# A change to a kernel

A Trainium2 kernel in raw Bass. Each change is traced through the code before it is run; then its result is given, and at the end why.

## The inputs

The reference program's inputs, by name, type and shape:

~~~text
x: float32 [64, 64, 256]
ctx_512: float32 [64, 64, 64]
L0_attn_Wq: float32 [16, 256, 16]
L0_attn_bq: float32 [16, 16]
L0_attn_Wk: float32 [4, 256, 16]
L0_attn_bk: float32 [4, 16]
L0_attn_Wv: float32 [4, 256, 16]
L0_attn_bv: float32 [4, 16]
L0_xattn_Wc: float32 [256, 256]
L0_xattn_bc: float32 [256]
L0_ffn_gate_weight: float32 [64, 256]
L0_ffn_Wg: float32 [64, 176, 256]
L0_ffn_Wu: float32 [64, 176, 256]
L0_ffn_Wd: float32 [64, 256, 176]
L0_ffn_Sg: float32 [352, 256]
L0_ffn_Su: float32 [352, 256]
L0_ffn_Sd: float32 [256, 352]
~~~

## The kernel

This version passes the check below. Parts that the changes do not touch are left out, as marked.

~~~python
import concourse.bass as bass
from concourse import mybir
from contextlib import ExitStack
F32 = mybir.dt.float32
BF16 = mybir.dt.bfloat16
I32 = mybir.dt.int32
U32 = mybir.dt.uint32
ALU = mybir.AluOpType
ACT = mybir.ActivationFunctionType
AX = mybir.AxisListType
B, S, E = 64, 64, 256
H, G, D = 16, 4, 16
NT = B * S // 128
GT = 4
NG = NT // GT
GB = 2 * GT
TOK = 128 * GT
HH = H // 2
HQ = H // 4
ZROW = (B * S + 96) * E // (128 * NG)
NZ = 262
FIRST, LAST = -12, 2 * NT + 10
# ... lines 23 to 27 left out
NE, M = 64, 176
MA = 112
MB = M - MA
MS = 352
NGRP, TOPG, TOPK = 8, 3, 6
# ... lines 33 to 38 stand in the diff
    return value if isinstance(value, int) else eng.to_reg(value)
def first(i):
    return isinstance(i, int) and i == 0
# ... lines 42 to 52 left out
class Ring:
# ... lines 54 to 56 left out
    def bank(self, name):
        return self.at[name] % NR
    def filled(self, name):
        return self.at[name] + 1
# ... lines 61 to 70 left out
def key_rows(g):
    h = (g - NG) // (NG // 2)
    return slice(NE * h, NE * (h + 1))
# ... lines 74 to 79 stand in the diff
def is_self(g):
    return 0 <= g < NG
def is_cross(g):
    return NG <= g < 2 * NG
def crossed(m):
    return NT <= m < 2 * NT
def routed(g):
    return NG <= g < 2 * NG
def ring_uses():
    uses = []
    for m in range(FIRST, LAST):
        if crossed(m - 2):
            uses.append((("OT", m - 2), "act"))
        if 0 <= m < 2 * NT:
# ... lines 94 to 125 left out
def attention_phase(nc, ctx, mem, w):
    def sem(name):
        return ctx.enter_context(nc.semaphore(f"a_{name}"))
    X, ident, ident_bf, mask, half_pow, zeros = (mem[k] for k in ("X", "ident", "ident_bf", "mask", "half_pow", "zeros"))
    xh, xhT, qT, kT, kbd, vT, vbd, ET, E_, mx, mv, st, rstd, nmr, rc, att, oT = (
# ... lines 131 to 138 stand in the diff
    s_mv = sem("ln_meanvar")
    s_ve = sem("ln_vareps")
    s_pw = sem("ln_power")
    s_rs = sem("ln_rstd")
    s_xh = sem("ln_out")
    s_fill = sem("ring_filled")
    s_act = sem("ring_act")
    s_dve = sem("ring_dve")
# ... lines 147 to 173 left out
    s_ex = sem("logit_exp")
    s_sm = sem("softmax_step")
    s_g8 = sem("groups_sorted")
# ... lines 177 to 182 stand in the diff
    ring = Ring(ring_uses())
    KDMA = 16 * H
    def bank(name):
        return banks[ring.bank(name)]
    def saved(name):
        who, count = ring.saved(name)
        return saver[who], count
    def emptied(name):
        who, count = ring.emptied(name)
        return saver[who], count
    with nc.Block() as block:
        @block.sync
        def _(sp):
            def block_keys(g):
# ... lines 197 to 202 left out
                for c in range(1 if g == 0 else 2):
                    for h in range(HH):
                        src = 16 * (2 * c + h // HQ)
                        sp.dma_start(kbd[g % 2][D * h:D * (h + 1), c, :, h % HQ, :],
                                     kT[src:src + D, :].rearrange("p (b k) -> p b k", k=S)).then_inc(s_kbd, 16)
# ... lines 208 to 223 left out
            rows = w["rows"][0:NT * 128, :].rearrange("(g t p) e -> g p t e", p=128, t=GT)
# ... lines 225 to 258 left out
        def _(pe):
# ... lines 260 to 277 left out
            def keys(g):
# ... lines 279 to 299 left out
            def scores(m):
# ... lines 301 to 307 left out
                for c in range(2):
                    if not cross:
                        for r, b in ((0, 0), (1, 0), (0, 1), (1, 1)):
                            rows = slice(64 * r, 64 * (r + 1))
                            nc.tensor.matmul(Sc[m % 2][64 * b:64 * (b + 1), r, 256 * c:256 * (c + 1)],
                                             ident_bf[rows, rows], mask[rows, :], start=True, stop=False)
                    for r, b in ((0, 0), (1, 0), (0, 1), (1, 1)):
                        rows = slice(64 * r, 64 * (r + 1))
# ... lines 316 to 354 left out
            def wc(m):
# ... lines 356 to 360 left out
                last.then_inc(s_fill, 1)
            def xn_t(g):
                for c in range(2):
                    out = empty_bank((f"XN{c}", g))
                    for t in range(GT):
                        if c == 0:
                            pe.wait_ge(s_xn, GT * (g - NG) + t + 1)
                        last = nc.tensor.transpose(out[:, 128 * t:128 * (t + 1)],
                                                   xhT[:, g % 2, t // 2, 256 * (t % 2) + 128 * c:256 * (t % 2) + 128 * (c + 1)],
                                                   ident[:])
                    last.then_inc(s_fill, 1)
            def logits(g):
                out = empty_bank(("LP", g))
                pe.wait_ge(*saved(("XN1", g)))
                for c in range(2):
                    last = nc.tensor.matmul(out[0:NE, :], gate[:, c, :], xnT[:, c, TOK * (g - NG):TOK * (g - NG + 1)],
                                            start=c == 0, stop=c == 1)
                last.then_inc(s_fill, 1)
            def logits_t(g):
                out = empty_bank(("LT", g))
                pe.wait_ge(*saved(("LP", g)))
                for t in range(GT):
                    last = nc.tensor.transpose(out[:, NE * t:NE * (t + 1)], logT[:, 128 * t:128 * (t + 1)],
                                               ident[0:NE, 0:NE])
# ... lines 385 to 393 stand in the diff
                if 0 <= m - 1 < 2 * NT:
                    pv(m - 1)
                if 0 <= m + 1 < 2 * NT:
# ... lines 397 to 399 left out
                if 0 <= m < 2 * NT:
# ... lines 401 to 432 left out
        def _(act):
# ... lines 434 to 439 left out
            def xt(g, v):
                name = (f"XT{v}", g)
                act.wait_ge(s_fill, ring.filled(name))
                src = bank(name)[:].rearrange("p (t c q) -> p c t q", t=2, c=2)
# ... lines 444 to 451 left out
            def keys(g):
# ... lines 453 to 456 left out
                src = bank(name)
# ... lines 458 to 462 left out
                else:
# ... lines 464 to 467 left out
                    src = src[64:128, :].rearrange("p (b k) -> p b k", k=S)
# ... lines 469 to 477 left out
            def values(g):
# ... lines 479 to 484 left out
                for h in range(2):
                    rows = slice(64 * h, 64 * (h + 1))
# ... lines 487 to 493 left out
            def probs(m):
                if m >= 2:
                    act.wait_ge(s_pv, m - 1)
                for v in range(2):
                    name = (f"TP{v}", m)
                    act.wait_ge(s_fill, ring.filled(name))
                    nc.scalar.copy(ET[:, m % 2, 4 * v:4 * v + 4].rearrange("p j q -> p (j q)"),
                                   bank(name)[:]).then_inc(s_act, 1)
            def route_norm(g):
                act.wait_ge(s_rrs, g - NG + 1)
                if g >= NG + 2:
                    act.wait_ge(s_row[g % 2], 16 * ((g - NG) // 2))
                    act.wait_ge(s_fill, ring.filled(("XN1", g - 2)))
                else:
                    act.wait_ge(s_fill, ring.filled(("Q1", g - 2 if g - 2 < NG else NG - 1)))
                for t in range(GT):
                    nc.scalar.activation(xhT[:, g % 2, t // 2, 256 * (t % 2):256 * (t % 2 + 1)],
                                         X[:, GT * (g - NG) + t, :], ACT.Identity,
                                         bias=rnmr[:, g % 2, t:t + 1], scale=rrstd[:, g % 2, t:t + 1]).then_inc(s_xn, 1)
            def xn_t(g):
                for c in range(2):
                    name = (f"XN{c}", g)
                    act.wait_ge(s_fill, ring.filled(name))
                    nc.scalar.copy(xnT[:, c, TOK * (g - NG):TOK * (g - NG + 1)], bank(name)[:]).then_inc(s_act, 1)
            def logits(g):
                name = ("LP", g)
                act.wait_ge(s_fill, ring.filled(name))
                if g >= NG + 1:
                    act.wait_ge(s_fill, ring.filled(("LT", g - 1)))
                nc.scalar.copy(logT[:], bank(name)[0:NE, :]).then_inc(s_act, 1)
            def logit_exp(g):
                act.wait_ge(*saved(("LT", g)))
                nc.scalar.activation(lg[:], lg[:], ACT.Exp).then_inc(s_ex, 1)
# ... lines 527 to 533 stand in the diff
            def first_keys():
                act.wait_ge(s_k, 1)
                for h in range(HH):
                    src = 16 * (2 + h // HQ)
                    act.dma_start(kbd[0][D * h:D * (h + 1), 1, :, h % HQ, :],
                                  kT[src:src + D, :].rearrange("p (b k) -> p b k", k=S)).then_inc(s_kbd, 16)
# ... lines 540 to 542 left out
            for m in range(FIRST, LAST):
                if crossed(m - 2):
                    out_t(m - 2)
                if 0 <= m < 2 * NT:
# ... lines 547 to 595 left out
        def _(dve):
# ... lines 597 to 609 left out
            def shift(m):
                dve.wait_ge(s_sc, m + 1)
                sc = Sc[m % 2][:].rearrange("p r (h k) -> p (r h) k", k=S)
# ... lines 613 to 657 left out
            def groups(g):
# ... lines 659 to 663 left out
                nc.vector.reduce_max(gs[:], lg[:].rearrange("p t (g e) -> p (t g) e", e=NE // NGRP),
                                     AX.X).then_inc(s_sm, 1)
                dve.wait_ge(s_sm, 3 * i + 1)
                nc.vector.reciprocal(r4[:], r4[:]).then_inc(s_sm, 1)
                dve.wait_ge(s_sm, 3 * i + 3)
                for t in range(GT):
                    nc.vector.max(g8[:, t, :], gs[:, NGRP * t:NGRP * (t + 1)]).then_inc(s_g8, 1)
            def groups_kept(g):
                i = g - NG
                dve.wait_ge(s_g8, 5 * i + 4)
                nc.vector.memset(g8[:, :, TOPG:8], -1.0).then_inc(s_g8, 1)
                dve.wait_ge(s_g8, 5 * i + 5)
                for t in range(GT):
                    nc.vector.match_replace(gs2[:, NGRP * t:NGRP * (t + 1)], g8[:, t, :],
                                            gs[:, NGRP * t:NGRP * (t + 1)], -1.0).then_inc(s_gm, 1)
                dve.wait_ge(s_gm, 5 * i + 4)
                nc.vector.tensor_scalar(gm[:], gs2[:], 0.0, None, ALU.is_lt).then_inc(s_gm, 1)
            def experts(g):
                i = g - NG
                dve.wait_ge(s_kept, i + 1)
                for t in range(GT):
                    nc.vector.max(t8[:, t, :], tmp[:, t, :]).then_inc(s_t8, 1)
                dve.wait_ge(s_t8, 5 * i + 4)
                nc.vector.memset(t8[:, :, TOPK:8], -1.0).then_inc(s_t8, 1)
                dve.wait_ge(s_t8, 5 * i + 5)
                for t in range(GT):
                    nc.vector.match_replace(tmp2[:, t, :], t8[:, t, :], tmp[:, t, :], -1.0).then_inc(s_te, 1)
                dve.wait_ge(s_te, 5 * i + 4)
                if i >= 2:
                    dve.wait_ge(s_fill, ring.filled(("WP", g - 2)))
# ... lines 694 to 705 stand in the diff
                    output(m - 1)
                if 0 <= m + 1 < 2 * NT:
                    shift(m + 1)
# ... lines 709 to 734 left out
        def _(pool):
# ... lines 736 to 770 left out
            def weigh(g):
                i = g - NG
                pool.wait_ge(s_scaled, i + 1)
                pool.wait_ge(s_te, 5 * (i + 1))
                if i >= 2:
                    pool.wait_ge(s_wst[g % 2], 16 * (i // 2))
                nc.gpsimd.tensor_tensor(wa[:, g % 2, :, weight_rows(g)], sc[:], wa[:, g % 2, :, key_rows(g)],
                                        ALU.mult).then_inc(s_wa, 1)
            def residual(m):
                pool.wait_ge(s_att, m + 1)
                nc.gpsimd.tensor_tensor(X[:, m, :], X[:, m, :], att[:, m % 2, :], ALU.add).then_inc(s_res, 1)
            def bias(g):
# ... lines 783 to 786 left out
                nc.gpsimd.tensor_tensor(X[:, GT * i:GT * (i + 1), :], X[:, GT * i:GT * (i + 1), :],
                                        w["bc_sb"][:].unsqueeze(1).to_broadcast([128, GT, E]),
                                        ALU.add).then_inc(s_b, 1)
            def values(g):
# ... lines 791 to 793 left out
                for h in range(2):
                    nc.gpsimd.tensor_scalar(vbd[:, g % 2, :, :, h, 0:D],
                                            w["ctx2"][:, i % 2].rearrange("p b (g d) -> p b g d", d=D),
                                            mem["halfmask"][:, h:h + 1], None, ALU.mult).then_inc(s_vb, 1)
            nc.gpsimd.memset(kbd[1][:], 0.0).then_inc(s_clr, 1)
            pool.wait_ge(s_clr, 1)
            nc.gpsimd.memset(vbd[:], 0.0).then_inc(s_clr, 1)
            pool.wait_ge(s_clr, 2)
# ... lines 802 to 808 stand in the diff
                    deviation((m + 6) // 4)
                if m % 4 == 1 and is_cross((m + 3) // 4):
# ... lines 811 to 819 left out
                if 0 <= m - 1 < NT:
                    residual(m - 1)
GE = 5
def late_pieces():
    out = []
    for g in range(GE, NG):
        out += [("U", g, u) for u in range(6)] + [("D", g, t) for t in range(GT)]
    return out
# ... lines 828 to 839 stand in the diff
    MC = [(0, 128), (128, 128), (256, MS - 256)]
    XP, GP, DP = P[0:2], P[2:4], P[4:6]
# ... lines 842 to 850 left out
    s_slot = sem("slots")
    s_up = sem("up")
    s_sil = sem("silu")
    s_hid = sem("hidden")
# ... lines 855 to 857 left out
    s_top = sem("top")
    s_cut = sem("cut")
# ... lines 860 to 865 stand in the diff
    s_list = sem("tokens_ready")
    s_over = sem("over")
# ... lines 868 to 871 left out
    s_g = [sem(f"gathered{j}") for j in range(EB)]
# ... lines 873 to 881 left out
    s_l = [sem(f"last_stored{j}") for j in range(EB)]
# ... lines 883 to 888 left out
    with nc.Block() as block:
        @block.sync
        def _(sp):
            def down_weights(e):
                for u, (m0, m) in enumerate(((0, MA), (MA, MB))):
                    sp.dma_start(wd[0:m, e % EB, E * u:E * (u + 1)], w["wd"][e, m0:m0 + m]).then_inc(s_w[e % EB], 16)
# ... lines 895 to 915 left out
        def _(pe):
# ... lines 917 to 961 left out
            def gate_up(e):
                j = e % EB
                pe.wait_ge(s_w[j], 48 * (e // EB + 1))
# ... lines 965 to 973 left out
            def expert_down(e):
                j = e % EB
# ... lines 976 to 983 left out
            early_up(0)
            for g in range(1, GE):
# ... lines 986 to 992 stand in the diff
                late(k)
            for e in range(NE + 2):
# ... lines 995 to 1003 left out
        def _(act):
            def gate(g):
                for c, (m0, m) in enumerate(MC):
# ... lines 1007 to 1009 left out
                    nc.scalar.activation(sg[0:m, c, :], P[2 * c][0:m, :], ACT.Silu).then_inc(s_sil, 1)
                    act.wait_ge(s_up, 6 * g + 2 * c + 2)
                    nc.scalar.copy(su[0:m, c, :], P[2 * c + 1][0:m, :]).then_inc(s_sil, 1)
            def save_down(g):
                for b in range(2):
# ... lines 1015 to 1017 left out
                    nc.scalar.copy(sh[:, 2 * b:2 * b + 2, :].rearrange("p t e -> p (t e)"), P[6 + b][:]).then_inc(s_sh, 1)
# ... lines 1019 to 1053 left out
        def _(pool):
            def hidden(g):
                for c, (m0, m) in enumerate(MC):
                    pool.wait_ge(s_sil, 6 * g + 2 * c + 2)
                    if g >= 1:
                        pool.wait_ge(s_dn, 2 * g)
                    nc.gpsimd.tensor_tensor(hT[0:m, c, :], sg[0:m, c, :], su[0:m, c, :], ALU.mult).then_inc(s_hid, 1)
            def add(g):
# ... lines 1062 to 1067 stand in the diff
                    pool.wait_ge(s_x, e - EB + 1)
                    pool.wait_ge(s_wc, e - EB + 1)
                pool.indirect_dma_start(xg[:, j, :], None, w["rows"],
                                        bass.IndirectOffsetOnAxis(ap=tokens[:, e:e + 1], axis=0)).then_inc(s_g[j], 16)
            def scatter(e):
                pool.wait_ge(s_o, e + 1)
                if e >= 2:
                    pool.wait_ge(s_s[e % 2], 16 * (e // 2))
# ... lines 1076 to 1082 stand in the diff
            nc.gpsimd.memset(lastrow[:], 0.0).then_inc(s_one, 1)
            pool.wait_ge(s_one, 3)
            for m, fill in ((own, 0.0), (lastone, 1.0), (lastrow, float(NT * 128 + CAP - 1))):
                nc.gpsimd.affine_select(out=m[:], in_=m[:], compare_op=ALU.not_equal, fill=fill, base=-(CAP - 1),
                                        pattern=[[0, 1]], channel_multiplier=1).then_inc(s_one, 1)
            hidden(0)
# ... lines 1089 to 1095 stand in the diff
            for e in range(EB):
                gather(e)
            add(GE - 1)
            pool.wait_ge(s_list, 2)
            for e in range(NE):
                if e >= 3:
                    scatter(e - 3)
                if e + EB < NE:
                    gather(e + EB)
# ... lines 1105 to 1109 left out
        def _(dve):
            def late_drain(k):
                kind, g, n = LATE[k]
                out = P[6 + k % 2]
                if kind == "U" and n % 2 == 1:
                    c, m = n // 2, MC[n // 2][1]
                    dve.wait_ge(s_late, k + 1)
                    dve.wait_ge(s_lsil, 3 * (g - GE) + c + 1)
                    nc.vector.tensor_tensor(hT[0:m, c, :], sg[0:m, c, :], out[0:m, :], ALU.mult).then_inc(s_lhid, 1)
                elif kind == "D":
                    x = X[:, GT * g + n, :]
                    dve.wait_ge(s_late, k + 1)
                    nc.vector.tensor_tensor(x, out[:, 0:E], x, ALU.add).then_inc(s_ladd, 1)
            def weights(e):
                j = e % EB
                dve.wait_ge(s_g[j], 16 * (e // EB + 1))
                nc.vector.tensor_scalar(wcol[:, j:j + 1], xg[:, j, E + e:E + e + 1], own[:], lastone[:],
                                        ALU.mult, ALU.add).then_inc(s_wc, 1)
            def hidden(e):
                dve.wait_ge(s_esil, e + 1)
                if e >= 2:
                    dve.wait_ge(s_d, e - 1)
                nc.vector.tensor_tensor(hid[0:MA, e % 2, 0, :], sil[0:MA, e % 2, 0:CAP],
                                        GP[e % 2][0:MA, 2 * CAP:3 * CAP], ALU.mult)
                nc.vector.tensor_tensor(hid[0:MB, e % 2, 1, :], sil[0:MB, e % 2, CAP:2 * CAP],
                                        GP[e % 2][MB:2 * MB, CAP:2 * CAP], ALU.mult).then_inc(s_h, 1)
            def weigh(e):
                j = e % EB
                dve.wait_ge(s_d, e + 1)
                dve.wait_ge(s_wc, e + 1)
                if e >= EB:
                    dve.wait_ge(s_s[e % 2], 16 * ((e - EB) // 2 + 1))
# ... lines 1142 to 1160 stand in the diff
                    dve.wait_ge(s_mcut, r)
                nc.vector.max(top[NE:128, 8 * r:8 * r + 8], both[NE:128, :]).then_inc(s_merge, 1)
                dve.wait_ge(s_merge, r + 3)
                nc.vector.match_replace(both[NE:128, :], top[NE:128, 8 * r:8 * r + 8], both[NE:128, :],
# ... lines 1165 to 1189 stand in the diff
            dve.wait_ge(s_one, 6)
# ... lines 1191 to 1201 stand in the diff
                if e < NE:
                    weights(e)
                if 0 <= e - 1 < NE:
                    hidden(e - 1)
# ... lines 1206 to 1209 left out
def final_phase(nc, ctx, mem, w):
    def sem(name):
        return ctx.enter_context(nc.semaphore(f"f_{name}"))
    X, wt, lastsb, y0, y1 = (mem[k] for k in ("X", "wt", "lastsb", "y0", "y1"))
# ... lines 1214 to 1223 left out
    with nc.Block() as block:
# ... lines 1225 to 1238 left out
        def _(pe):
            pe.wait_ge(s_last, 32)
            for b in range(2 * NG):
                if b >= 8:
                    pe.wait_ge(s_xo, b - 7)
                for t in range(2):
                    at = 256 * (b % NG) + 128 * t
                    rows = weight_rows(NG + b // 2)
# ... lines 1247 to 1250 left out
        def _(pool):
            for g in range(NG):
                rows = slice(GT * g, GT * (g + 1))
# ... lines 1254 to 1256 left out
        def _(dve):
            def over(b):
                dve.wait_ge(s_ov, b + 1)
                xt = X[:, 2 * b:2 * b + 2, :]
                nc.vector.tensor_tensor(xt, P[b % 8][:].rearrange("p (t e) -> p t e", e=E), xt, ALU.add).then_inc(s_xo, 1)
            for b in range(4):
                over(b)
            for g in range(NG):
# ... lines 1265 to 1269 left out
                rows = slice(GT * g, GT * (g + 1))
                nc.vector.tensor_tensor(X[:, rows, :], X[:, rows, :], y0[:, rows, :], ALU.add).then_inc(s_x, 1)
def decoder_layer(nc, x, ctx_rows, wq, bq, wk, bk, wv, bv, wc, bc, gate, sgu, sd, wgu, wd, out):
    ctx = ExitStack()
    with ctx:
        def sb(name, shape, dt=F32):
            return stack[-1].enter_context(nc.sbuf_tensor(name, shape, dt))
        def pb(name, shape, dt=F32):
            return stack[-1].enter_context(nc.psum_tensor(name, shape, dt))
        stack = [ctx]
        rows_d = nc.dram_tensor("rows_d", (NT * 128 + CAP, E + NE), F32, kind="Internal").ap()
        sums_d = [nc.dram_tensor(f"sum{k}_d", (NT * 128 + CAP, E), F32, kind="Internal").ap() for k in range(2)]
        lasts_d = nc.dram_tensor("lasts_d", (NE, E), F32, kind="Internal").ap()
        mem = {}
        mem["X"] = sb("X", [128, NT, E])
        mem["ident"] = sb("ident", [128, 128])
        mem["half_pow"] = sb("half_pow", [128, GT])
        mem["mv"] = sb("mv", [128, GT, 2])
        mem["st"] = sb("st", [128, GT, 6])
# ... lines 1289 to 1302 stand in the diff
                            ("wa", [128, 2, GT, 2 * NE]), ("rmv", [128, 2, GT, 2]), ("rst", [128, GT, 6]),
                            ("rrstd", [128, 2, GT]), ("rnmr", [128, 2, GT])):
            mem[name] = sb(name, shape)
# ... lines 1306 to 1314 left out
        mem["xhT"] = sb("xhT", [128, 2, 2, TOK])
        mem["qT"] = sb("qT", [128, 2, 2, TOK])
        mem["kT"] = sb("kT", [64, TOK])
# ... lines 1318 to 1321 left out
        mem["E"] = sb("E", [128, 2, H * S])
# ... lines 1323 to 1338 left out
        s_const = ctx.enter_context(nc.semaphore("constants"))
# ... lines 1340 to 1346 left out
        with nc.Block() as block:
            @block.gpsimd
            def _(pool):
                for n, (m, value) in enumerate(((mem["ident"], 0.0), (mem["mask"], 0.0))):
                    nc.gpsimd.memset(m[:], value).then_inc(s_zero, 1)
                pool.wait_ge(s_zero, 2)
                nc.gpsimd.affine_select(out=mem["ident"][:], in_=mem["ident"][:], compare_op=ALU.not_equal, fill=1.0,
                                        base=0, pattern=[[-1, 128]], channel_multiplier=1).then_inc(s_const, 1)
                for h in range(2):
                    m = mem["mask"][64 * h:64 * (h + 1), :].rearrange("p (h k) -> p h k", k=S)
                    pool.wait_ge(s_const, h + 1)
                    nc.gpsimd.affine_select(out=m, in_=m, compare_op=ALU.is_ge, fill=MASKED,
                                            base=0, pattern=[[0, HQ], [-1, S]],
# ... lines 1360 to 1367 stand in the diff
                    nc.vector.memset(mem["halfmask"][64 * h:64 * (h + 1), h:h + 1], 1.0)
                    nc.vector.memset(mem["halfmask"][64 * h:64 * (h + 1), 1 - h:2 - h], 0.0)
                nc.vector.memset(mem["kbd"][0][:], 0.0)
                nc.vector.memset(zeros[:], 0.0)
                dve.wait_ge(s_const, 1)
                nc.vector.tensor_copy(mem["ident_bf"][:], mem["ident"][:]).then_inc(s_vconst, 1)
            @block.sync
            def _(sp):
                x_rows = x.rearrange("(n p) e -> p n e", p=128)
                sp.dma_start(mem["X"][:, 0:GT, :], x_rows[:, 0:GT, :]).then_inc(w["s_x0"], 16)
# ... lines 1378 to 1386 left out
        mem["banks"] = [pb(f"bank{k}", [128, 512]) for k in range(8)]
        mem["tokens"] = sb("tokens", [CAP, NE], I32)
        mem["targets"] = sb("targets", [CAP, NE], I32)
        w["sgu_sb"] = sb("sgu_sb", [128, 2, 2 * MS])
        w["sd_sb"] = sb("sd_sb", [128, 3, E])
        w["wgu_sb"] = sb("wgu_sb", [128, EB, 4 * M])
        w["wd_sb"] = sb("wd_sb", [MA, EB, 2 * E])
# ... lines 1394 to 1402 stand in the diff
            mem[name] = sb(name, shape)
        moe_phase(nc, ctx, mem, w)
# ... lines 1405 to 1407 left out
        mem["y0"] = sb("y0", [128, NT, E])
        mem["y1"] = sb("y1", [128, NT, E])
# ... lines 1410 to 1444 left out
~~~

## The check

Each version is built for the chip and then run in the instruction-level simulator with its race detector on. The run must end, and the outputs must be finite and agree with the reference within bounds. A version can fail by a data race, a semaphore race, a deadlock, NaN or inf, wrong values, a read of memory that it has not written, or a refusal by the build. The simulator fills memory that was never written with NaN and refuses most reads of bytes that still belong to an earlier tile.

## Change 1, to the kernel above

~~~diff
--- before.py
+++ after.py
@@ -33,6 +33,11 @@
 CAP = 96
 EB = 8
 NOKEY = float(2 ** 20)
+BT = 4
+NB = NT * 128 // BT // 2
+GBL = TOK // BT
+UNIT = 2 ** BT
+ROUND = float(3 * 2 ** (22 + BT))
 def due(value):
     return not isinstance(value, int) or value > 0
 def ready(eng, value):
@@ -74,6 +79,9 @@
 def weight_rows(g):
     h = 1 - (g - NG) // (NG // 2)
     return slice(NE * h, NE * (h + 1))
+def half_blocks(g):
+    i = (g - NG) % (NG // 2)
+    return slice(GBL * i, GBL * (i + 1))
 def half_cols(g):
     i = (g - NG) % (NG // 2)
     return slice(TOK * i, TOK * (i + 1))
@@ -131,8 +139,8 @@
         mem[k] for k in ("xh", "xhT", "qT", "kT", "kbd", "vT", "vbd", "ET", "E", "mx", "amv", "ast", "arstd", "nmr",
                          "rc", "att", "oT"))
     Sc, O, banks = mem["Sc"], mem["O"], mem["ring"]
-    xnT, gate, desc, logT, lg, m4, r4, sc, gs, gs2, g8, gm, tmp, tmp2, t8, wa, rmv, rst, rrstd, rnmr = (
-        mem[k] for k in ("xnT", "gate", "desc", "logT", "lg", "m4", "r4", "sc", "gs", "gs2", "g8", "gm", "tmp",
+    xnT, gate, desc, pack, logT, lg, m4, r4, sc, gs, gs2, g8, gm, tmp, tmp2, t8, wa, rmv, rst, rrstd, rnmr = (
+        mem[k] for k in ("xnT", "gate", "desc", "pack", "logT", "lg", "m4", "r4", "sc", "gs", "gs2", "g8", "gm", "tmp",
                          "tmp2", "t8", "wa", "rmv", "rst", "rrstd", "rnmr"))
     s_in, s_x0, s_x, s_ctx, n_in, n_x = (w[k] for k in ("s_in", "s_x0", "s_x", "s_ctx", "n_in", "n_x"))
     s_st = sem("ln_stats")
@@ -177,6 +185,9 @@
     s_gm = sem("group_step")
     s_t8 = sem("experts_sorted")
     s_te = sem("experts_step")
+    s_pk = sem("pack_matrix")
+    s_packed = sem("packed")
+    s_blk = sem("blocks")
     s_wa = sem("weights")
     s_wk = sem("weights_t_saved")
     saver = {"act": s_act, "dve": s_dve}
@@ -385,9 +396,16 @@
                 last.then_inc(s_fill, 1)
             def weights_t(g):
                 out = empty_bank(("WP", g))
+                if g == NG:
+                    pe.wait_ge(s_pk, 1 + BT)
+                pe.wait_ge(s_te, 5 * (g - NG + 1))
+                for t in range(GT):
+                    last = nc.tensor.matmul(out[NE:128, 128 // BT * t:128 // BT * (t + 1)],
+                                            wa[:, g % 2, t, key_rows(g)], pack[:], start=True, stop=True)
+                last.then_inc(s_packed, 1)
                 pe.wait_ge(s_wa, g - NG + 1)
                 for t in range(GT):
-                    last = nc.tensor.transpose(out[:, 128 * t:128 * (t + 1)], wa[:, g % 2, t, :], ident[:])
+                    last = nc.tensor.transpose(out[0:NE, 128 * t:128 * (t + 1)], wa[:, g % 2, t, weight_rows(g)], ident[:])
                 last.then_inc(s_fill, 1)
             pe.wait_ge(s_in, n_in)
             for m in range(FIRST, LAST):
@@ -527,7 +545,7 @@
             def weights_t(g):
                 name = ("WP", g)
                 act.wait_ge(s_fill, ring.filled(name))
-                nc.scalar.copy(mem["wt"][weight_rows(g), half_cols(g)], bank(name)[weight_rows(g), :]).then_inc(s_wk, 1)
+                nc.scalar.copy(mem["wt"][weight_rows(g), half_cols(g)], bank(name)[0:NE, :]).then_inc(s_wk, 1)
             def exp(m):
                 act.wait_ge(s_sub, m + 1)
                 nc.scalar.activation(E_[:, m % 2, :], E_[:, m % 2, :], ACT.Exp).then_inc(s_exp, 1)
@@ -694,12 +712,15 @@
                     dve.wait_ge(s_wst[g % 2], 16 * (i // 2))
                 nc.vector.tensor_scalar(wa[:, g % 2, :, key_rows(g)], tmp2[:], 0.0, None, ALU.is_lt).then_inc(s_te, 1)
             def keys(g):
-                i, name = g - NG, ("WP", g)
-                dve.wait_ge(s_fill, ring.filled(name))
-                dve.wait_ge(s_wk, i + 1)
-                nc.vector.scalar_tensor_tensor(out=mem["keys"][key_rows(g), half_cols(g)], in0=desc[key_rows(g), :],
-                                               scalar=float(TOK * i), in1=bank(name)[key_rows(g), :],
-                                               op0=ALU.subtract, op1=ALU.mult).then_inc(s_dve, 1)
+                i, packed = g - NG, bank(("WP", g))[NE:128, 0:GBL]
+                blk = mem["keys"][key_rows(g), half_blocks(g)]
+                dve.wait_ge(s_packed, i + 1)
+                nc.vector.scalar_tensor_tensor(out=blk, in0=packed, scalar=0.0, in1=desc[key_rows(g), half_blocks(g)],
+                                               op0=ALU.is_gt, op1=ALU.mult).then_inc(s_blk, 1)
+                dve.wait_ge(s_blk, i + 1)
+                if i < NG - 1:
+                    dve.wait_ge(s_wk, i + 1)
+                nc.vector.tensor_tensor(blk, blk, packed, ALU.add).then_inc(s_dve, 1)
             for m in range(FIRST, LAST):
                 if 0 <= m - 1 < 2 * NT:
                     recip(m - 1)
@@ -802,7 +823,16 @@
             for h in range(2):
                 nc.gpsimd.tensor_scalar(vbd[:, :, :, :, h, D], vbd[:, :, :, :, h, D], mem["halfmask"][:, h:h + 1], None,
                                         ALU.add).then_inc(s_clr, 1)
+            def pack_matrix():
+                nc.gpsimd.memset(pack[:], 0.0).then_inc(s_pk, 1)
+                for i in range(BT):
+                    pool.wait_ge(s_pk, i + 1)
+                    nc.gpsimd.affine_select(out=pack[:], in_=pack[:], compare_op=ALU.not_equal,
+                                            fill=float(2 ** (BT - 1 - i)), base=-i, pattern=[[-BT, 128 // BT]],
+                                            channel_multiplier=1).then_inc(s_pk, 1)
             for m in range(FIRST, LAST):
+                if m == 8:
+                    pack_matrix()
                 if m % 4 == 3 and is_self((m + 9) // 4):
                     deviation((m + 9) // 4)
                 if m % 4 == 2 and is_cross((m + 6) // 4):
@@ -828,12 +858,11 @@
 def moe_phase(nc, ctx, mem, w):
     def sem(name):
         return ctx.enter_context(nc.semaphore(f"m_{name}"))
-    X, ident, xnT, key, wt, kw, nz, top2, both, thr, top, tokf, slot, mark, lastk, sg, su, hT, sh, tokens, targets = (
-        mem[k] for k in ("X", "ident", "xnT", "keys", "wt", "kw", "nz", "top2", "both", "thr", "top", "tokf", "slot",
+    X, ident, xnT, key, wt, kw, nz, tk, outs, top1, low, left, cand, off, bits, top2, both, thr, top, tokf, slot, mark, lastk, sg, su, hT, sh, tokens, targets = (
+        mem[k] for k in ("X", "ident", "xnT", "keys", "wt", "kw", "nz", "tk", "outs", "top1", "low", "left", "cand", "off", "bits", "top2", "both", "thr", "top", "tokf", "slot",
                          "mark", "lastk", "sg", "su", "hT", "sh", "tokens", "targets"))
     xg, xT, sil, hid, wcol, own, lastone, lastrow = (
         mem[k] for k in ("xg", "xT", "sil", "hid", "wcol", "own", "lastone", "lastrow"))
-    outs = nz[0:CAP, :].rearrange("p (j e) -> p j e", e=E)
     P = mem["banks"]
     sgu, sd, wgu, wd = w["sgu_sb"], w["sd_sb"], w["wgu_sb"], w["wd_sb"]
     s_w = w["s_w"]
@@ -860,6 +889,12 @@
     s_merge = sem("halves_merged")
     s_mcut = sem("merge_cut")
     s_nz = sem("keys_or_none")
+    s_top1 = sem("blocks_top")
+    s_cut1 = sem("blocks_cut")
+    s_unp = sem("unpacked")
+    s_min = sem("last_block")
+    s_bit = sem("last_bits")
+    s_tk = sem("tokens_keys")
     s_thr = sem("threshold")
     s_tok = sem("token_step")
     s_tt = sem("tokens_t")
@@ -986,7 +1021,7 @@
                 early_up(g)
                 early_down(g - 1)
             pe.wait_ge(s_sil, 6 * (GE - 1) + 1)
-            pe.wait_ge(s_tok, 6)
+            pe.wait_ge(s_tok, 7)
             nc.tensor.transpose(P[0][0:CAP, 0:NE], tokf[NE:128, :], ident[NE:128, NE:128]).then_inc(s_tt, 1)
             early_down(GE - 1)
             for k in range(AHEAD):
@@ -1062,6 +1097,32 @@
                 pool.wait_ge(s_sh, 2 * (g + 1))
                 nc.gpsimd.tensor_tensor(X[:, GT * g:GT * (g + 1), :], X[:, GT * g:GT * (g + 1), :], sh[:],
                                         ALU.add).then_inc(s_add, 1)
+            def last_token():
+                rows = slice(0, 128)
+                pool.wait_ge(s_min, 4)
+                pool.wait_ge(s_slot, 2)
+                v = lastk[rows, 0:1]
+                base, left = lastk[rows, 1:2], lastk[rows, 2:3]
+                nc.gpsimd.tensor_scalar(base, v, -(UNIT - 1) / 2, ROUND, ALU.add, ALU.add).then_inc(s_bit, 1)
+                pool.wait_ge(s_bit, 1)
+                nc.gpsimd.tensor_scalar(base, base, -ROUND, None, ALU.add).then_inc(s_bit, 1)
+                pool.wait_ge(s_bit, 2)
+                nc.gpsimd.tensor_tensor(left, v, base, ALU.subtract).then_inc(s_bit, 1)
+                nc.gpsimd.tensor_scalar(off[rows, :], off[rows, :], base, None, ALU.subtract).then_inc(s_bit, 1)
+                for i in range(BT):
+                    bit = float(2 ** (BT - 1 - i))
+                    pool.wait_ge(s_bit, 4 + 2 * i)
+                    nc.gpsimd.tensor_scalar(bits[rows, i:i + 1], left, bit, bit, ALU.is_ge, ALU.mult).then_inc(s_bit, 1)
+                    pool.wait_ge(s_bit, 5 + 2 * i)
+                    nc.gpsimd.tensor_tensor(left, left, bits[rows, i:i + 1], ALU.subtract).then_inc(s_bit, 1)
+                pool.wait_ge(s_bit, 4 + 2 * BT)
+                nc.gpsimd.tensor_scalar(bits[rows, :], bits[rows, :], 0.0, None, ALU.is_gt).then_inc(s_bit, 1)
+                pool.wait_ge(s_bit, 5 + 2 * BT)
+                nc.gpsimd.tensor_tensor(off[rows, :], off[rows, :], bits[rows, :], ALU.mult).then_inc(s_bit, 1)
+                pool.wait_ge(s_bit, 6 + 2 * BT)
+                nc.gpsimd.tensor_scalar(bits[rows, :], bits[rows, :], 0.0, -NOKEY, ALU.is_equal, ALU.mult).then_inc(s_bit, 1)
+                pool.wait_ge(s_bit, 7 + 2 * BT)
+                nc.gpsimd.tensor_tensor(off[rows, :], off[rows, :], bits[rows, :], ALU.add).then_inc(s_bit, 1)
             def gather(e):
                 j = e % EB
                 if e >= EB:
@@ -1076,7 +1137,9 @@
                 pool.indirect_dma_start(w["sums"][e % 2],
                                         bass.IndirectOffsetOnAxis(ap=targets[:, e:e + 1], axis=0),
                                         outs[:, e % EB, :], None, compute_op=ALU.add).then_inc(s_s[e % 2], 16)
-            nc.gpsimd.iota(slot[:], pattern=[[1, CAP]], base=0, channel_multiplier=0,
+            nc.gpsimd.iota(slot[:], pattern=[[UNIT, CAP]], base=0, channel_multiplier=0,
+                           allow_small_or_imprecise_dtypes=True).then_inc(s_slot, 1)
+            nc.gpsimd.iota(off[:], pattern=[[UNIT, BT]], base=0, channel_multiplier=0,
                            allow_small_or_imprecise_dtypes=True).then_inc(s_slot, 1)
             nc.gpsimd.memset(own[:], 1.0).then_inc(s_one, 1)
             nc.gpsimd.memset(lastone[:], 0.0).then_inc(s_one, 1)
@@ -1089,7 +1152,14 @@
             nc.gpsimd.tensor_scalar(nz[:], key[:], 0.0, NOKEY, ALU.is_equal, ALU.mult).then_inc(s_nz, 1)
             pool.wait_ge(s_nz, 1)
             nc.gpsimd.tensor_tensor(nz[:], nz[:], key[:], ALU.add).then_inc(s_nz, 1)
-            for g in range(1, GE):
+            hidden(1)
+            nc.gpsimd.iota(tk[:], pattern=[[-UNIT, NT * 64]], base=NT * 128 * UNIT, channel_multiplier=0,
+                           allow_small_or_imprecise_dtypes=True).then_inc(s_tk, 1)
+            add(0)
+            hidden(2)
+            add(1)
+            last_token()
+            for g in range(3, GE):
                 hidden(g)
                 add(g - 1)
             pool.wait_ge(s_list, 1)
@@ -1142,19 +1212,48 @@
                     dve.wait_ge(s_l[j], 16 * (e // EB))
                 nc.vector.tensor_scalar(outs[:, j, :], DP[e % 2][0:CAP, 0:E], wcol[:, j:j + 1], None,
                                         ALU.mult).then_inc(s_o, 1)
-            for r in range(CAP // 8):
+            rounds = CAP // 8
+            for r in range(rounds):
                 src = key if r == 0 else kw
                 if r >= 1:
+                    dve.wait_ge(s_cut1, r)
+                nc.vector.max(top1[:, 8 * r:8 * r + 8], src[:]).then_inc(s_top1, 1)
+                if r < rounds - 1:
+                    dve.wait_ge(s_top1, r + 1)
+                    nc.vector.match_replace(kw[:], top1[:, 8 * r:8 * r + 8], src[:], 0.0).then_inc(s_cut1, 1)
+            dve.wait_ge(s_nz, 2)
+            nc.vector.tensor_reduce(lastk[:, 3:4], nz[:], AX.X, ALU.min).then_inc(s_min, 1)
+            dve.wait_ge(s_top1, rounds)
+            nc.vector.tensor_scalar(low[:], top1[:], -(UNIT - 1) / 2, ROUND, ALU.add, ALU.add).then_inc(s_unp, 1)
+            dve.wait_ge(s_unp, 1)
+            nc.vector.tensor_scalar(low[:], low[:], -ROUND, None, ALU.add).then_inc(s_unp, 1)
+            dve.wait_ge(s_min, 1)
+            nc.vector.tensor_copy(lastk[NE:128, 4:5], lastk[0:NE, 3:4]).then_inc(s_min, 1)
+            nc.vector.tensor_copy(lastk[0:NE, 4:5], lastk[NE:128, 3:4]).then_inc(s_min, 1)
+            dve.wait_ge(s_unp, 2)
+            nc.vector.tensor_tensor(left[:], top1[:], low[:], ALU.subtract).then_inc(s_unp, 1)
+            dve.wait_ge(s_min, 3)
+            nc.vector.tensor_tensor(lastk[:, 0:1], lastk[:, 3:4], lastk[:, 4:5], ALU.min).then_inc(s_min, 1)
+            for i in range(BT):
+                bit = float(2 ** (BT - 1 - i))
+                dve.wait_ge(s_unp, 3 * i + 3)
+                nc.vector.tensor_scalar(cand[:, i, :], left[:], bit, None, ALU.is_ge).then_inc(s_unp, 1)
+                dve.wait_ge(s_unp, 3 * i + 4)
+                nc.vector.scalar_tensor_tensor(out=left[:], in0=cand[:, i, :], scalar=-bit, in1=left[:],
+                                               op0=ALU.mult, op1=ALU.add).then_inc(s_unp, 1)
+                nc.vector.scalar_tensor_tensor(out=cand[:, i, :], in0=low[:], scalar=float(UNIT * i), in1=cand[:, i, :],
+                                               op0=ALU.subtract, op1=ALU.mult).then_inc(s_unp, 1)
+            dve.wait_ge(s_unp, 3 * BT + 3)
+            every = cand[:].rearrange("p i s -> p (i s)")
+            for r in range(rounds):
+                if r >= 1:
                     dve.wait_ge(s_cut, r)
-                nc.vector.max(top2[:, 8 * r:8 * r + 8], src[:]).then_inc(s_top, 1)
+                nc.vector.max(top2[:, 8 * r:8 * r + 8], every).then_inc(s_top, 1)
                 dve.wait_ge(s_top, r + 1)
-                nc.vector.match_replace(kw[:], top2[:, 8 * r:8 * r + 8], src[:], 0.0).then_inc(s_cut, 1)
-            dve.wait_ge(s_nz, 2)
-            nc.vector.tensor_reduce(lastk[:, 3:4], nz[:], AX.X, ALU.min).then_inc(s_cut, 1)
+                if r < rounds - 1:
+                    nc.vector.match_replace(every, top2[:, 8 * r:8 * r + 8], every, 0.0).then_inc(s_cut, 1)
             nc.vector.tensor_copy(both[NE:128, 0:CAP], top2[0:NE, :]).then_inc(s_merge, 1)
             nc.vector.tensor_copy(both[NE:128, CAP:2 * CAP], top2[NE:128, :]).then_inc(s_merge, 1)
-            dve.wait_ge(s_cut, CAP // 8 + 1)
-            nc.vector.tensor_copy(lastk[NE:128, 4:5], lastk[0:NE, 3:4]).then_inc(s_tok, 1)
             dve.wait_ge(s_merge, 2)
             for r in range(CAP // 8):
                 if r >= 1:
@@ -1165,25 +1264,27 @@
                                         0.0).then_inc(s_mcut, 1)
             dve.wait_ge(s_mcut, CAP // 8)
             nc.vector.tensor_copy(thr[NE:128, :], top[NE:128, CAP - 2:CAP - 1]).then_inc(s_thr, 1)
-            nc.vector.tensor_copy(thr[0:NE, :], top[NE:128, CAP - 2:CAP - 1]).then_inc(s_thr, 1)
+            nc.vector.tensor_scalar(thr[0:NE, :], top[NE:128, CAP - 2:CAP - 1], float(UNIT * NT * 64), None,
+                                    ALU.add).then_inc(s_thr, 1)
+            dve.wait_ge(s_bit, 8 + 2 * BT)
+            nc.vector.tensor_reduce(lastk[NE:128, 2:3], off[NE:128, :], AX.X, ALU.max).then_inc(s_tok, 1)
+            nc.vector.tensor_scalar(mark[NE:128, :], top[NE:128, :], 0.0, None, ALU.is_equal).then_inc(s_tok, 1)
             dve.wait_ge(s_tok, 1)
-            nc.vector.tensor_tensor(lastk[NE:128, 0:1], lastk[NE:128, 3:4], lastk[NE:128, 4:5],
-                                    ALU.min).then_inc(s_tok, 1)
+            nc.vector.tensor_scalar(lastk[NE:128, 5:6], lastk[NE:128, 2:3], float(-UNIT * NT * 128),
+                                    NOKEY + UNIT * (CAP - 1), ALU.is_lt, ALU.mult).then_inc(s_tok, 1)
             dve.wait_ge(s_tok, 2)
-            nc.vector.tensor_scalar(lastk[NE:128, 1:2], lastk[NE:128, 0:1], float(NT * 128),
-                                    -(NOKEY + CAP - 1), ALU.is_gt, ALU.mult).then_inc(s_tok, 1)
-            nc.vector.tensor_scalar(mark[NE:128, :], top[NE:128, :], 0.0, None, ALU.is_equal).then_inc(s_tok, 1)
-            dve.wait_ge(s_tok, 4)
             dve.wait_ge(s_slot, 1)
             nc.vector.tensor_tensor(mark[NE:128, :], mark[NE:128, :], slot[NE:128, :], ALU.mult).then_inc(s_tok, 1)
-            dve.wait_ge(s_tok, 5)
+            dve.wait_ge(s_tok, 3)
+            nc.vector.tensor_tensor(lastk[NE:128, 2:3], lastk[NE:128, 2:3], lastk[NE:128, 5:6],
+                                    ALU.add).then_inc(s_tok, 1)
+            dve.wait_ge(s_tok, 4)
             nc.vector.scalar_tensor_tensor(out=mark[NE:128, :], in0=top[NE:128, :], scalar=-1.0,
-                                           in1=mark[NE:128, :], op0=ALU.mult, op1=ALU.add).then_inc(s_mcut, 1)
-            nc.vector.tensor_tensor(lastk[NE:128, 2:3], lastk[NE:128, 0:1], lastk[NE:128, 1:2],
-                                    ALU.add).then_inc(s_mcut, 1)
-            dve.wait_ge(s_mcut, CAP // 8 + 2)
-            nc.vector.tensor_scalar(tokf[NE:128, 0:CAP - 1], mark[NE:128, 0:CAP - 1], float(NT * 128), None, ALU.add)
-            nc.vector.tensor_scalar(tokf[NE:128, CAP - 1:CAP], lastk[NE:128, 2:3], -1.0, float(NT * 128),
+                                           in1=mark[NE:128, :], op0=ALU.mult, op1=ALU.add).then_inc(s_tok, 1)
+            dve.wait_ge(s_tok, 6)
+            nc.vector.tensor_scalar(tokf[NE:128, 0:CAP - 1], mark[NE:128, 0:CAP - 1], 1.0 / UNIT, float(NT * 128),
+                                    ALU.mult, ALU.add)
+            nc.vector.tensor_scalar(tokf[NE:128, CAP - 1:CAP], lastk[NE:128, 2:3], 1.0 / UNIT, float(NT * 128),
                                     ALU.mult, ALU.add).then_inc(s_tok, 1)
             dve.wait_ge(s_tt, 1)
             nc.vector.tensor_copy(tokens[:], P[0][0:CAP, 0:NE]).then_inc(s_list, 1)
@@ -1191,11 +1292,9 @@
             nc.vector.tensor_scalar(targets[:], P[0][0:CAP, 0:NE], own[:], lastrow[:], ALU.mult,
                                     ALU.add).then_inc(s_list, 1)
             dve.wait_ge(s_thr, 2)
-            for h in range(2):
-                src, dst = slice(NE * h, NE * (h + 1)), slice(NE * (1 - h), NE * (2 - h))
-                nc.vector.tensor_scalar(kw[dst, :], key[src, :], thr[src, :], None, ALU.is_lt).then_inc(s_over, 1)
-            dve.wait_ge(s_over, 2)
-            nc.vector.tensor_tensor(wt[:], wt[:], kw[:], ALU.mult)
+            dve.wait_ge(s_tk, 1)
+            nc.vector.scalar_tensor_tensor(out=wt[:], in0=tk[:], scalar=thr[:], in1=wt[:], op0=ALU.is_lt,
+                                           op1=ALU.mult).then_inc(s_over, 1)
             for k in range(AHEAD):
                 late_drain(k)
             for e in range(NE + 2):
@@ -1289,14 +1388,14 @@
         mem["rstd"] = sb("rstd", [128, GT])
         w = dict(gate=gate, x=x, ctx=ctx_rows, wq=wq, bq=bq, wk=wk, bk=bk, wv=wv, bv=bv, wc=wc, bc=bc, rows=rows_d,
                  sums=sums_d, lasts=lasts_d, wgu=wgu, wd=wd, sgu=sgu, sd=sd, out=out)
-        mem["keys"] = sb("keys", [128, NT * 64])
+        mem["keys"] = sb("keys", [128, NB])
         mem["wt"] = sb("wt", [128, NT * 64])
         early = ExitStack()
         stack.append(early)
         mem["xnT"] = sb("xnT", [128, 2, NT * 128])
         attn = ExitStack()
         stack.append(attn)
-        for name, shape in (("gate", [128, 2, NE]), ("desc", [128, TOK]), ("logT", [NE, TOK]), ("lg", [128, GT, NE]),
+        for name, shape in (("gate", [128, 2, NE]), ("desc", [128, NB]), ("pack", [128, 128 // BT]), ("logT", [NE, TOK]), ("lg", [128, GT, NE]),
                             ("m4", [128, GT]), ("r4", [128, GT]), ("sc", [128, GT, NE]), ("gs", [128, GT * NGRP]),
                             ("gs2", [128, GT * NGRP]), ("g8", [128, GT, 8]), ("gm", [128, GT * NGRP]),
                             ("tmp", [128, GT, NE]), ("tmp2", [128, GT, NE]), ("t8", [128, GT, 8]),
@@ -1360,8 +1459,11 @@
                                             channel_multiplier=1).then_inc(s_const, 1)
                 pool.wait_ge(s_const, 3)
                 nc.gpsimd.memset(mem["half_pow"][:], -0.5).then_inc(s_const, 1)
-                nc.gpsimd.iota(mem["desc"][:], pattern=[[-1, TOK]], base=NT * 128, channel_multiplier=0,
-                               allow_small_or_imprecise_dtypes=True).then_inc(s_const, 1)
+                for h in range(2):
+                    pool.wait_ge(s_const, 4 + h)
+                    nc.gpsimd.iota(mem["desc"][NE * h:NE * (h + 1), :], pattern=[[-BT * UNIT, NB]],
+                                   base=(NT * 128 - BT * NB * h) * UNIT, channel_multiplier=0,
+                                   allow_small_or_imprecise_dtypes=True).then_inc(s_const, 1)
             @block.vector
             def _(dve):
                 for h in range(2):
@@ -1394,9 +1496,11 @@
         w["s_w"] = [ctx.enter_context(nc.semaphore(f"expert_weights{j}")) for j in range(EB)]
         moe = ExitStack()
         stack.append(moe)
-        for name, shape in (("kw", [128, NT * 64]), ("nz", [128, NT * 64]), ("top2", [128, CAP]), ("both", [128, 2 * CAP]),
+        for name, shape in (("kw", [128, NB]), ("nz", [128, NB]), ("tk", [128, NT * 64]), ("outs", [CAP, EB, E]), ("top1", [128, CAP]),
+                            ("low", [128, CAP]), ("left", [128, CAP]), ("cand", [128, BT, CAP]), ("off", [128, BT]), ("bits", [128, BT]),
+                            ("top2", [128, CAP]), ("both", [128, 2 * CAP]),
                             ("thr", [128, 1]), ("top", [128, CAP]), ("tokf", [128, CAP]), ("slot", [128, CAP]),
-                            ("mark", [128, CAP]), ("lastk", [128, 5]), ("sg", [128, 3, TOK]), ("su", [128, 3, TOK]),
+                            ("mark", [128, CAP]), ("lastk", [128, 6]), ("sg", [128, 3, TOK]), ("su", [128, 3, TOK]),
                             ("hT", [128, 3, TOK]), ("sh", [128, GT, E]), ("xg", [CAP, EB, E + NE]),
                             ("xT", [128, 2, 2, CAP]), ("sil", [128, 2, 2 * CAP]), ("hid", [MA, 2, 2, CAP]),
                             ("wcol", [CAP, EB]), ("own", [CAP, 1]), ("lastone", [CAP, 1]), ("lastrow", [CAP, 1])):
~~~

### Trace

1. The diff in order.
 - Constants: BT=4, NB=4096/4/2=512, GBL=128, UNIT=16, ROUND=3·2^26. `half_blocks(g)` slices 128·i.
 - Attention unpacks `pack`; `s_pk`, `s_packed` and `s_blk` are new.
 - PE `weights_t`: four matmuls into WP rows 64:128, then transposes into rows 0:64. ACT copies from rows 0:64.
 - DVE `keys`: two operations on `keys[128,512]`.
 - Pool: `pack_matrix` at m == 8.
 - MoE: `outs` gets its own buffer; `top1, low, left, cand, off, bits, tk` are new. The PE wait on `s_tok` goes from 6 to 7.
 - Pool `last_token`, `off` and `tk` iotas; the add/hidden loop is unrolled.
 - DVE: block maxima, unpacking, token list, `wt` mask.
 - Allocation: `lastk` has 6 columns. `desc` is filled by two iotas.

2. `pack`: the select tests p − 4j − i, so `pack[4j+i, j]` becomes 2^(3−i), that is 8, 4, 2, 1. The memset gives `s_pk` 1; the loop waits 1..4 and ends at 5. PE waits `1 + BT` = 5 at g == NG. Pool reaches m == 8 long before routing. PE reads fully written bytes.

3. Does PE read `wa` key rows in time? `experts` adds 5 to `s_te` per group (four `match_replace`, one `is_lt`), and PE waits `5 * (g - NG + 1)`: 5, 20 at i=3, 40 at i=7. Each matmul has lhsT [128,64], rhs [128,32], output [64,32] at columns 32t; four fill 0:128 = GBL. Slot reuse at i ≥ 2 waits for `filled(("WP", g - 2))`, incremented by the transposes, which PE completes after the matmuls. Sums reach at most 15, exact.

4. Does the transposes' start flag or bank sharing harm `packed`? The Trainium skill's PSUM page says `first_mm` clears bits, not data, over the written quadrants of the bank. Matmuls use quadrants 2 and 3, transposes 0 and 1, and nothing accumulates. DVE's `is_gt` may read rows 64:128 while PE writes, or ACT reads, rows 0:64 of that bank. The same page says different quadrants of one bank may be accessed at the same time, so this is legal, though it is the boldest overlap in the change.

5. Is the WP bank released before ACT has read it? The `s_dve` increment sits on the second DVE operation, which waits `s_wk` ≥ i+1 for i = 0..6. At i = 7 the wait is absent. Group 15 needs the last tokens' residuals, so its WP appears to be the last ring use; the lines of `ring_uses` that would show it are left out. What DVE touches there is rows 64:128 while ACT reads 0:64, so the pair itself is disjoint.

6. Key values: desc for half h, block b is 16·(4096 − 2048h) − 64b, from 65536 down to 64 at h=1, b=511. A nonempty block holds 16·(4096 − token0) + packed, an empty one 0. `s_blk` orders the two writes. `in0` is in PSUM at partition 64 and `in1` in SBUF at 0 or 64; at most one operand is in PSUM, and only one is an SBUF tensor. `s_const` rises 4, 5, 6 with waits 4 and 5, all on Pool.

7. DVE rounds: `s_top1` reaches 12 and `s_cut1` 11; r=11 waits 11. Ninety-six blocks per half contain its first 96 tokens. Rounding: ROUND lies between 2^27 and 2^28, where fp32 steps by 16. A value 64k+b minus 7.5, b in 1..15, lies in [64k−6.5, 64k+7.5], so it rounds to 64k; zero goes to 0. The result is stored before ROUND is subtracted.

8. Unpacking semaphores: `s_unp` is 1, 2, 3 before the loop. Trip 0: wait 3, inc 4, wait 4, inc 5 and 6. Trip 1 waits 6; trip 3 waits 12 and ends at 15 = `3 * BT + 3`. Could the third operation overwrite `cand[:, i]` while the second still reads it? No wait stands between, and this is a write after a read on one engine: the VectorE page makes the next operation start only after the pipe empties; its warning concerns stale reads after writes, and it does not say whether a write after a read needs a wait, so this pair, whose writer itself reads exactly `cand[:, i, :]`, is only likely safe. `cand` becomes 16·(4096 − token) or a zero.

9. Second rounds: `s_cut` gets 11 increments, and r=11 waits 11. The wait on `s_top` 12 lies outside the `if`, so the merge copies see all of `top2`. `s_mcut` ends at 12, the value waited.

10. `last_token`: `s_min` goes 1 (reduce), 2, 3 (cross copies), 4 (minimum); Pool waits 4. `s_bit` goes 1..4, then 5..12 over four trips (waits 4,5 up to 10,11), then 13, 14, 15, 16; DVE waits `8 + 2 * BT` = 16. `off` is written by the second iota, covered by `s_slot` 2. Present bits give 16i − base, absent ones −2^20; the maximum is the last token. With no key at all, v = 2^20 rounds to itself, all bits are absent, and DVE adds 2^20 + 1520, giving 1520/16 + 4096 = 4191, the spare row. Token 0 gives −65536, not below the limit.

11. Can Pool waiting here close a cycle? DVE needs only `s_nz` 2, incremented earlier on Pool. `hidden(2)` and `add(1)` rest on PE and ACT work preceding the PE wait on `s_tok`. The hidden/add order is as before, so no cycle appears.

12. `s_tok`: reduce 1, mark 2, column 5 at 3, mark times slot 4, column 2 at 5, mark 6, tokf 7. Each wait (1, 2, 3, 4, 6) covers its operands, column 2's earlier reader included. PE waits 7. `s_slot` ≥ 1 means the first iota, as Pool's cores each take instructions in order.

13. Mask: `tk[j]` = 65536 − 16j. Rows 64:128 hold tokens j and use thr as it is; rows 0:64 hold 2048+j, whose key is `tk` − 32768, so adding 32768 to thr matches. With thr = 0, the smallest `tk` is 32784, not below 32768. `s_thr` 2 and `s_tk` 1 cover the operands. The removed `s_over` wait protected `kw`, no longer used there.

14. Space: `keys` gives back 6 KiB; MoE buffers go from 16 KiB for `kw`+`nz` to 20 KiB for `kw`+`nz`+`tk`+`outs`, plus about 2.7 KiB of small ones. Net growth is under 1 KiB. Separating `outs` from `nz` removes an alias.

15. No fault followed to a failure. The riskiest access is DVE reading `packed` while PE transposes into the same bank, closed by `out[0:NE, ...]` lying in other quadrants and by the wait on `s_packed`. A detector stricter than quadrants, or an unseen later ring use, is the remaining risk. The forecast is a pass.

Verdict before the run: it passes the check (chance of passing: 77 in 100).

### Result

The version passed the check.

## Why change 1 passed

A near version was refused by the build:

~~~text
AssertionError: tensor_scalar on nc.gpsimd: op0=mod and op1=is_ge must each be one of bypass, add, subtract, mult, max, min, is_equal, is_gt, is_ge, is_le, is_lt, the Pool engine's TENSOR_SCALAR op set (neuron-cc: NCC_IXCG966 "Instruction engine check failed (Pool)"; a bit-vector op pair is a Vector-engine-only form there, NCC_IBIR766). not_equal and the bit-vector ops run on nc.vector.tensor_scalar; divide, pow, mod and abs_max on neither engine's tensor_scalar
  line 1497, in decoder_layer: moe_phase(nc, ctx, mem, w)
  line 1088, in moe_phase: @block.gpsimd
  line 1155, in _: last_token()
[cut]
~~~

From that version to this one (the hunks that bear on the fault; 9 others are left out):

~~~diff
--- before.py
+++ after.py
@@ -38,4 +38,5 @@
 GBL = TOK // BT
 UNIT = 2 ** BT
+ROUND = float(3 * 2 ** (22 + BT))
 def due(value):
     return not isinstance(value, int) or value > 0
@@ -1099,20 +1099,28 @@
                                         ALU.add).then_inc(s_add, 1)
             def last_token():
-                rows = slice(NE, 128)
-                pool.wait_ge(s_min, 3)
+                rows = slice(0, 128)
+                pool.wait_ge(s_min, 4)
                 pool.wait_ge(s_slot, 2)
                 v = lastk[rows, 0:1]
+                base, left = lastk[rows, 1:2], lastk[rows, 2:3]
+                nc.gpsimd.tensor_scalar(base, v, -(UNIT - 1) / 2, ROUND, ALU.add, ALU.add).then_inc(s_bit, 1)
+                pool.wait_ge(s_bit, 1)
+                nc.gpsimd.tensor_scalar(base, base, -ROUND, None, ALU.add).then_inc(s_bit, 1)
+                pool.wait_ge(s_bit, 2)
+                nc.gpsimd.tensor_tensor(left, v, base, ALU.subtract).then_inc(s_bit, 1)
+                nc.gpsimd.tensor_scalar(off[rows, :], off[rows, :], base, None, ALU.subtract).then_inc(s_bit, 1)
                 for i in range(BT):
-                    nc.gpsimd.tensor_scalar(bits[rows, i:i + 1], v, float(2 ** (BT - i)), float(2 ** (BT - 1 - i)),
-                                            ALU.mod, ALU.is_ge).then_inc(s_bit, 1)
-                nc.gpsimd.tensor_scalar(lastk[rows, 1:2], v, float(UNIT), None, ALU.mod).then_inc(s_bit, 1)
-                pool.wait_ge(s_bit, BT + 1)
-                nc.gpsimd.tensor_tensor(lastk[rows, 1:2], v, lastk[rows, 1:2], ALU.subtract).then_inc(s_bit, 1)
-                pool.wait_ge(s_bit, BT + 2)
-                nc.gpsimd.tensor_scalar(off[rows, :], off[rows, :], lastk[rows, 1:2], None, ALU.subtract).then_inc(s_bit, 1)
-                pool.wait_ge(s_bit, BT + 3)
+                    bit = float(2 ** (BT - 1 - i))
+                    pool.wait_ge(s_bit, 4 + 2 * i)
+                    nc.gpsimd.tensor_scalar(bits[rows, i:i + 1], left, bit, bit, ALU.is_ge, ALU.mult).then_inc(s_bit, 1)
+                    pool.wait_ge(s_bit, 5 + 2 * i)
+                    nc.gpsimd.tensor_tensor(left, left, bits[rows, i:i + 1], ALU.subtract).then_inc(s_bit, 1)
+                pool.wait_ge(s_bit, 4 + 2 * BT)
+                nc.gpsimd.tensor_scalar(bits[rows, :], bits[rows, :], 0.0, None, ALU.is_gt).then_inc(s_bit, 1)
+                pool.wait_ge(s_bit, 5 + 2 * BT)
                 nc.gpsimd.tensor_tensor(off[rows, :], off[rows, :], bits[rows, :], ALU.mult).then_inc(s_bit, 1)
+                pool.wait_ge(s_bit, 6 + 2 * BT)
                 nc.gpsimd.tensor_scalar(bits[rows, :], bits[rows, :], 0.0, -NOKEY, ALU.is_equal, ALU.mult).then_inc(s_bit, 1)
-                pool.wait_ge(s_bit, BT + 5)
+                pool.wait_ge(s_bit, 7 + 2 * BT)
                 nc.gpsimd.tensor_tensor(off[rows, :], off[rows, :], bits[rows, :], ALU.add).then_inc(s_bit, 1)
             def gather(e):
@@ -1219,21 +1225,24 @@
             nc.vector.tensor_reduce(lastk[:, 3:4], nz[:], AX.X, ALU.min).then_inc(s_min, 1)
             dve.wait_ge(s_top1, rounds)
-            nc.vector.tensor_scalar(low[:], top1[:], float(UNIT), None, ALU.mod).then_inc(s_unp, 1)
-            for i in range(BT):
-                nc.vector.tensor_scalar(cand[:, i, :], top1[:], float(2 ** (BT - i)), float(2 ** (BT - 1 - i)),
-                                        ALU.mod, ALU.is_ge).then_inc(s_unp, 1)
+            nc.vector.tensor_scalar(low[:], top1[:], -(UNIT - 1) / 2, ROUND, ALU.add, ALU.add).then_inc(s_unp, 1)
             dve.wait_ge(s_unp, 1)
-            nc.vector.scalar_tensor_tensor(out=low[:], in0=low[:], scalar=-1.0, in1=top1[:], op0=ALU.mult,
-                                           op1=ALU.add).then_inc(s_unp, 1)
+            nc.vector.tensor_scalar(low[:], low[:], -ROUND, None, ALU.add).then_inc(s_unp, 1)
             dve.wait_ge(s_min, 1)
             nc.vector.tensor_copy(lastk[NE:128, 4:5], lastk[0:NE, 3:4]).then_inc(s_min, 1)
-            dve.wait_ge(s_unp, BT + 2)
+            nc.vector.tensor_copy(lastk[0:NE, 4:5], lastk[NE:128, 3:4]).then_inc(s_min, 1)
+            dve.wait_ge(s_unp, 2)
+            nc.vector.tensor_tensor(left[:], top1[:], low[:], ALU.subtract).then_inc(s_unp, 1)
+            dve.wait_ge(s_min, 3)
+            nc.vector.tensor_tensor(lastk[:, 0:1], lastk[:, 3:4], lastk[:, 4:5], ALU.min).then_inc(s_min, 1)
             for i in range(BT):
+                bit = float(2 ** (BT - 1 - i))
+                dve.wait_ge(s_unp, 3 * i + 3)
+                nc.vector.tensor_scalar(cand[:, i, :], left[:], bit, None, ALU.is_ge).then_inc(s_unp, 1)
+                dve.wait_ge(s_unp, 3 * i + 4)
+                nc.vector.scalar_tensor_tensor(out=left[:], in0=cand[:, i, :], scalar=-bit, in1=left[:],
+                                               op0=ALU.mult, op1=ALU.add).then_inc(s_unp, 1)
                 nc.vector.scalar_tensor_tensor(out=cand[:, i, :], in0=low[:], scalar=float(UNIT * i), in1=cand[:, i, :],
                                                op0=ALU.subtract, op1=ALU.mult).then_inc(s_unp, 1)
-            dve.wait_ge(s_min, 2)
-            nc.vector.tensor_tensor(lastk[NE:128, 0:1], lastk[NE:128, 3:4], lastk[NE:128, 4:5],
-                                    ALU.min).then_inc(s_min, 1)
-            dve.wait_ge(s_unp, 2 * BT + 2)
+            dve.wait_ge(s_unp, 3 * BT + 3)
             every = cand[:].rearrange("p i s -> p (i s)")
             for r in range(rounds):
~~~

The place most easily broken was splitting a packed key into block base and presence bits on Pool and VectorE. The near version used `ALU.mod` there. Its build stopped in `last_token()`, because `op0=mod and op1=is_ge` lies outside the Pool TENSOR_SCALAR op set; the message adds that `mod` runs on "neither engine's tensor_scalar". VectorE's `low` and `cand` lines in that version used `mod` too, so they would likely have been refused next (not run). The rule comes from the message.

This version uses only add, subtract, mult, is_ge, is_gt and is_equal in Pool's `tensor_scalar`, all in the listed set. The line that replaces `mod` is `nc.gpsimd.tensor_scalar(base, v, -(UNIT - 1) / 2, ROUND, ALU.add, ALU.add)`, with the same form for `low`. ROUND = 3·2^26 lies between 2^27 and 2^28, where fp32 steps by 16. For a block key 64k+b with b in 1..15, the shifted value lies in 64k−6.5 to 64k+7.5 and rounds to 64k; 0 gives 0, and 2^20 gives 2^20.

Bits are then peeled off with `is_ge` and a subtraction. Each step that reads an earlier step's result waits on `s_bit` or `s_unp`; `s_bit` ends at 16 and `s_unp` at 15, exactly what DVE waits for.

On a chip. No chip run of this version is shown, and a pass in the simulator leaves that open.

The trace in hindsight. Step 7 decided the values, with step 10 for the Pool chain. Neither compared the Pool `tensor_scalar` ops with the allowed set, which is what refused the near version, so the build risk went untested.

Step 8 is false in "makes the next operation start only after the pipe empties": the VectorE page adds that "A next op that is not held starts earlier". These operands all start in quadrant 0, so by its held rule the quadrants hold nothing. The run settles only that the detector accepts this write after read.

The result also settles step 4's doubt for the checker: the quadrant-split bank use is accepted. Step 5 rested on left-out lines of `ring_uses`, and step 11 partly on left-out PE and ACT lines. The other recounted values agree.

To carry over. When a change moves arithmetic such as a modulus onto Pool or VectorE `tensor_scalar`, check each ALU op against that engine's allowed set, then check any rounding substitute at its extreme values.
